# A change to a kernel

A Trainium2 kernel in Tile for eight cores. Each change is traced through the code before it is run; then its result is given, and at the end why.

## The inputs

From the reference program:

~~~python
kernel_name = 'mk_conv_attn_hybrid_d2_conv_nhwc768_r4_fec9df'
~~~

The reference program's inputs, by name, type and shape, before any split over the cores:

~~~text
x: bfloat16 [4, 16, 16, 192]
L0_conv_gate_w: bfloat16 [8, 192]
L0_conv_fc1_w: bfloat16 [8, 512, 192]
L0_conv_fc1_b: bfloat16 [8, 512]
L0_conv_fc2_w: bfloat16 [8, 192, 512]
L0_conv_fc2_b: bfloat16 [8, 192]
L0_conv_w1_w: bfloat16 [512, 192]
L0_conv_w1_b: bfloat16 [512]
L0_conv_w3_w: bfloat16 [512, 192]
L0_conv_w3_b: bfloat16 [512]
L0_conv_w2_w: bfloat16 [192, 512]
L0_conv_w2_b: bfloat16 [192]
L1_attn_w_qkv: bfloat16 [576, 192]
L1_attn_w_out: bfloat16 [192, 192]
L1_attn_b_out: bfloat16 [192]
L1_ffn_w_gate: bfloat16 [192, 16]
L1_ffn_expert_bias: bfloat16 [16]
L1_ffn_wg: bfloat16 [16, 192, 384]
L1_ffn_wu: bfloat16 [16, 192, 384]
L1_ffn_wd: bfloat16 [16, 384, 192]
L1_ffn_swg: bfloat16 [192, 384]
L1_ffn_swu: bfloat16 [192, 384]
L1_ffn_swd: bfloat16 [384, 192]
~~~

## The kernel

This version passes the check below.

~~~python
import numpy as np
import ml_dtypes
from concourse import mybir
import concourse.bass as bass
from concourse.libnrt import PhysicalAddress
from concourse.masks import make_identity
from concourse.replica_groups import get_dma_mask_from_physical, logical_to_physical_core_id
F32 = mybir.dt.float32
BF = mybir.dt.bfloat16
HF = mybir.dt.float16
ACT = mybir.ActivationFunctionType
ALU = mybir.AluOpType
AX = mybir.AxisListType
PE_POOL = mybir.EngineType.Pool
GROUPS = [list(range(8))]
LN2_A, LN2_B = 1.1142578125, 0.6220703125
def input_shard_spec():
    b = ("core_a", "core_b")
    return {
        "x": (b, None, None, None),
        "L0_conv_fc1_w": ("hbm", None, None),
        "L0_conv_fc1_b": ("hbm", None),
        "L0_conv_fc2_w": ("hbm", None, None),
        "L0_conv_fc2_b": ("hbm", None),
        "L0_conv_w1_w": ("hbm", None),
        "L0_conv_w1_b": ("hbm",),
        "L0_conv_w3_w": ("hbm", None),
        "L0_conv_w3_b": ("hbm",),
        "L0_conv_w2_w": (None, "hbm"),
    }
PLAN = (
    "e1 D0 m2 e2 v0 D1 m3 x0 D2 e3 T0 m4 x1 c0 f2 D3 e4 T1 P0 m5 x2 c1 f2 D4 e5 T2 P1 c2 f2 D5 x3 T3 P2 c3 f2 x4 T4 P3 c4 f2"
    " P4 n0 f3 x5 T5 c5 P5 n1"
)
def pair_matrices():
    m = np.zeros((64, 2, 128), np.float32)
    for p in range(64):
        for q in range(128):
            if p // 2 == (q % 64) // 2:
                m[p, 0, q] = 0.5
                m[p, 1, q] = 0.5 if p % 2 == 0 else -0.5
    return m
def kernel(tc, ins, outs):
    nc = tc.nc
    same = (np.arange(128)[:, None] % 32) == (np.arange(128)[None, :] % 32)
    mask_np = np.concatenate([same * 1.0, same * -LN2_B], 1).astype(np.float16)
    pm_dram = nc.inline_tensor(pair_matrices().reshape(64, 256))
    mask_dram = nc.inline_tensor(mask_np)
    with tc.sbuf_pool(name="sb", bufs=1) as sb, tc.sbuf_pool(name="rot", bufs=3) as rot:
        rcv = sb.tile([128, 2, 2, 192], F32, name="rcv")
        oall = sb.tile([128, 8, 192], BF, name="oall")
        warm = sb.tile([128, 512], BF, name="warm")
        nc.vector.memset(warm[:], 0.0)
        nc.vector.memset(oall[:], 0.0)
        with tc.collective(
            replica_groups=GROUPS, shared_outs=[rcv[:], oall[:]], sems=2
        ) as cc:
            with tc.manual_schedule():
                body(tc, nc, cc, sb, rot, ins, outs, rcv, oall, pm_dram, mask_dram, warm)
def body(tc, nc, cc, sb, rot, ins, outs, rcv, oall, pm_dram, mask_dram, warm):
    V, S, T, G = nc.vector, nc.scalar, nc.tensor, nc.gpsimd
    x16 = sb.tile([128, 2, 192], BF, name="x16")
    nc.sync.dma_start(
        out=x16[:], in_=ins["x"].rearrange("o h w c -> (o h w) c").rearrange("(p j) c -> p j c", j=2)
    )
    w13 = sb.tile([128, 2, 2, 192], BF, name="w13")
    S.dma_start(out=w13[:, 0], in_=ins["L0_conv_w1_w"].rearrange("(p i) c -> p i c", i=2))
    S.dma_start(out=w13[:, 1], in_=ins["L0_conv_w3_w"].rearrange("(p i) c -> p i c", i=2))
    pm = sb.tile([64, 2, 128], F32, name="pm")
    nc.sync.dma_start(out=pm[:], in_=pm_dram[:, :].rearrange("p (a b) -> p a b", a=2))
    w2a = sb.tile([128, 256], BF, name="w2a")
    w2b = sb.tile([64, 256], BF, name="w2b")
    S.dma_start(out=w2a[:], in_=ins["L0_conv_w2_w"][0:128, :])
    S.dma_start(out=w2b[:], in_=ins["L0_conv_w2_w"][128:192, :])
    S.preload_act_table(ACT.Gelu)
    wf1 = sb.tile([128, 4, 4, 192], BF, name="wf1")
    wf2a = sb.tile([128, 4, 512], BF, name="wf2a")
    wf2b = sb.tile([128, 2, 512], BF, name="wf2b")
    b1 = sb.tile([128, 4, 4], BF, name="b1")
    f1w, f2w = ins["L0_conv_fc1_w"], ins["L0_conv_fc2_w"]
    for pr in range(2):
        es = slice(2 * pr, 2 * pr + 2)
        for e in (2 * pr, 2 * pr + 1):
            nc.sync.dma_start(out=wf1[:, e], in_=f1w[e].rearrange("(p i) c -> p i c", i=4))
        nc.sync.dma_start(out=wf2a[:, es], in_=f2w[es, 0:128, :].rearrange("e c i -> c e i"))
        for a in range(2):
            nc.sync.dma_start(out=wf2b[64 * a : 64 * a + 64, pr], in_=f2w[2 * pr + a, 128:192, :])
    ident = sb.tile([128, 128], BF, name="ident")
    make_identity(nc, ident[:])
    mhalf = sb.tile([128, 1], F32, name="mhalf")
    G.memset(mhalf[:], -0.5)
    epst = sb.tile([128, 1], F32, name="epst")
    G.memset(epst[:], 1e-5)
    waug = sb.tile([128, 2, 5], HF, name="waug")
    G.memset(waug[:], 0.5)
    pid = G.partition_id()
    gw = sb.tile([8, 192], BF, name="gw")
    G.dma_start(out=gw[0:4], in_=ins["L0_conv_gate_w"][bass.ds((pid % 2) * 4, 4), :])
    G.dma_start(out=gw[4:8], in_=ins["L0_conv_gate_w"][bass.ds(4 - (pid % 2) * 4, 4), :])
    b13 = sb.tile([128, 2, 2], BF, name="b13")
    G.dma_start(out=b13[:, 0], in_=ins["L0_conv_w1_b"].rearrange("(p i) -> p i", i=2))
    G.dma_start(out=b13[:, 1], in_=ins["L0_conv_w3_b"].rearrange("(p i) -> p i", i=2))
    identh = sb.tile([128, 128], HF, name="identh")
    V.tensor_copy(out=identh[:], in_=ident[:])
    identl = sb.tile([128, 128], HF, name="identl")
    V.tensor_scalar(out=identl[:], in0=ident[:], scalar1=LN2_A, scalar2=None, op0=ALU.mult)
    def tr2(out, lo, hi=None, ident=ident):
        hi = lo if hi is None else hi
        p = lo.shape[0]
        T.transpose(out[0:64], lo, ident[0:p, 0:p])
        T.transpose(out[64:128], hi, ident[0:p, 0:p])
    z = sb.tile([128, 2, 192], F32, name="z")
    wqkT = sb.tile([128, 3, 2, 8, 32], BF, name="wqkT")
    vv = sb.tile([128, 2, 12, 17], HF, name="vv")
    wvT = sb.tile([128, 3, 96], BF, name="wvT")
    woT = sb.tile([96, 2, 192], BF, name="woT")
    with tc.psum_pool(name="psA", bufs=2) as pa:
        def dummies(n, ps):
            for _ in range(n):
                T.matmul(ps[:, 0:512], lhsT=warm[:, 0:128], rhs=warm[:], start=True, stop=True)
        dps = pa.tile([128, 512], F32, name="dps", tag="o")
        dummies(5, dps)
        gps = pa.tile([128, 4], F32, name="gps", tag="o")
        xTl = pa.tile([64, 3, 256], BF, name="xTl", tag="fb")
        for k in range(3):
            for j in range(2):
                T.transpose(xTl[:, k, j * 128 : j * 128 + 128], x16[:, j, k::3], ident[:])
        xTp = pa.tile([128, 3, 256], BF, name="xTp", tag="fa")
        for k in range(3):
            for j in range(2):
                tr2(xTp[:, k, j * 128 : j * 128 + 128], x16[:, j, k::3])
        st6 = sb.tile([64, 2, 6], F32, name="st6")
        mv = sb.tile([64, 2], F32, name="mv")
        xflat = xTl[:].rearrange("p k t -> p (k t)")
        for h in range(2):
            V.bn_stats(out=st6[:, h, :], in_=xflat[:, 384 * h : 384 * h + 384])
        V.bn_aggr(out=mv[:], in_=st6[:].rearrange("p a b -> p (a b)"))
        def tr_batch(items):
            ps = pa.tile([128, 8, 128], BF, name="tps", tag="tp")
            for n, a in enumerate(items):
                if isinstance(a, tuple):
                    tr2(ps[:, n, :], *a)
                else:
                    T.transpose(ps[:, n, :], a, ident[:])
            return ps
        def pk(ap, k):
            return ap.rearrange("p a c -> p (a c)")[:, k::3]
        w13T = sb.tile([128, 2, 3, 128], BF, name="w13T")
        ps = tr_batch([pk(w13[:, g], k) for g in range(2) for k in range(3)])
        S.copy(out=w13T[:].rearrange("p g k c -> p (g k) c"), in_=ps[:, 0:6, :])
        T.matmul(gps[:, 1:2], lhsT=pm[:, 0, :], rhs=epst[0:64], start=True, stop=False, skip_group_check=True)
        T.matmul(gps[:, 0:2], lhsT=pm[:, 0, :], rhs=mv[:, 0:2], start=False, stop=True, skip_group_check=True)
        T.matmul(gps[:, 2:3], lhsT=pm[:, 1, :], rhs=mv[:, 0:1], start=False, stop=True, skip_group_check=True)
        gr = sb.tile([128, 1], F32, name="gr")
        gs = sb.tile([128, 3], F32, name="gs")
        V.tensor_copy(out=gs[:], in_=gps[:, 0:3])
        V.scalar_tensor_tensor(out=gr[:], in0=gs[:, 2:3], scalar=gs[:, 2:3], in1=gs[:, 1:2], op0=ALU.mult, op1=ALU.add)
        rs = sb.tile([128, 1], F32, name="rs")
        G.tensor_tensor(out=rs[:], in0=gr[:], in1=mhalf[:], op=ALU.pow)
        G.dma_start(out=b1[:], in_=ins["L0_conv_fc1_b"].rearrange("e (p i) -> p e i", i=4))
        bb = sb.tile([5, 192], BF, name="bb")
        G.dma_start(out=bb[0:4], in_=ins["L0_conv_fc2_b"][:, :])
        G.dma_start(out=bb[4:5], in_=ins["L0_conv_w2_b"][:].unsqueeze(0))
        maskt = sb.tile([128, 256], HF, name="maskt")
        G.dma_start(out=maskt[:], in_=mask_dram[:, :])
        bo = sb.tile([128, 192], BF, name="bo")
        G.dma_start(out=bo[:], in_=ins["L1_attn_b_out"][:].partition_broadcast(128))
        wgt = sb.tile([64, 3, 16], BF, name="wgt")
        G.dma_start(out=wgt[:], in_=ins["L1_ffn_w_gate"].rearrange("(p k) e -> p k e", k=3))
        eb = sb.tile([128, 16], BF, name="eb")
        G.dma_start(out=eb[:], in_=ins["L1_ffn_expert_bias"][:].partition_broadcast(128))
        G.memset(wqkT[:], 0.0)
        G.memset(vv[:, :, :, 16:17], 1.0)
        f1T = sb.tile([128, 4, 6, 128], BF, name="f1T")
        f2T = sb.tile([128, 4, 4, 192], BF, name="f2T")
        def ev(eng, out, in_):
            if eng is S:
                S.copy(out=out, in_=in_)
            else:
                V.tensor_copy(out=out, in_=in_)
        def prep1(x, e):
            ps = tr_batch([pk(wf1[:, x, 2 * i : 2 * i + 2], k) for i in range(2) for k in range(3)])
            ev(e, f1T[:, x], ps[:, 0:6])
        def prep3(pr, e):
            es = slice(2 * pr, 2 * pr + 2)
            ps = tr_batch([wf2b[:, pr, ic::4] for ic in range(4)])
            ev(e, f2T[:, es, :, 128:192], ps[:, 0:4, :].rearrange("p i (e c) -> p e i c", e=2))
        def prep4(pr, e):
            es = slice(2 * pr, 2 * pr + 2)
            ps = tr_batch([wf2a[:, e_, ic::4] for e_ in (2 * pr, 2 * pr + 1) for ic in range(4)])
            ev(e, f2T[:, es, :, 0:128], ps[:].rearrange("p (e i) c -> p e i c", e=2))
        prep1(0, S)
        w2T = sb.tile([128, 2, 192], BF, name="w2T")
        gwT = sb.tile([64, 3, 8], BF, name="gwT")
        ps = pa.tile([128, 512], BF, name="tps2", tag="o")
        for ic in range(2):
            T.transpose(ps[:, 192 * ic : 192 * ic + 128], w2a[:, ic::2], ident[:])
            T.transpose(ps[:, 192 * ic + 128 : 192 * ic + 192], w2b[:, ic::2], ident[0:64, 0:64])
        prep1(1, S)
        for k in range(3):
            T.transpose(ps[0:64, 384 + 8 * k : 392 + 8 * k], gw[:, k::3], ident[0:8, 0:8])
        dps = pa.tile([128, 512], F32, name="dps2", tag="fb")
        dummies(5, dps)
        xnT = sb.tile([128, 3, 256], HF, name="xnT")
        for k in range(3):
            V.tensor_scalar(
                out=xnT[:, k, :], in0=xTp[:, k, :], scalar1=gs[:, 0:1], scalar2=rs[:],
                op0=ALU.subtract, op1=ALU.mult,
            )
        V.tensor_copy(out=gwT[:].rearrange("p a c -> p (a c)"), in_=ps[0:64, 384:408])
        V.tensor_copy(out=w2T[:].rearrange("p a c -> p (a c)"), in_=ps[:, 0:384])
        hs = sb.tile([128, 2, 256], HF, name="hs")
        pgu = [pa.tile([128, 2, 256], F32, name=f"pgu{a}", tag="f" + "ab"[a]) for a in range(2)]
        for g in range(2):
            for k in range(3):
                for a in range(2):
                    T.matmul(pgu[a][:, g], lhsT=w13T[64 * a : 64 * a + 64, g, k], rhs=xnT[64 * a : 64 * a + 64, k],
                             start=(k == 0), stop=(k == 2))
        lgp = pa.tile([128, 2, 8], F32, name="lgp", tag="o")
        for j in range(2):
            for k in range(3):
                T.matmul(
                    lgp[:, j, :], lhsT=xnT[0:64, k, j * 128 : j * 128 + 128], rhs=gwT[:, k, :],
                    start=(k == 0), stop=(k == 2),
                )
        gg = sb.tile([128, 2, 256], HF, name="gg")
        for ic in range(2):
            S.activation(out=gg[:, ic], in_=pgu[ic][:, 0], func=ACT.Gelu, bias=b13[:, 0, ic : ic + 1])
        hh = [sb.tile([128, 4, 256], HF, name=f"hh{e}") for e in range(4)]
        def fc1(e):
            pp = [pa.tile([128, 2, 256], F32, name=f"pf{a}", tag="f" + "ab"[a]) for a in range(2)]
            for i in range(2):
                for k in range(3):
                    for a in range(2):
                        T.matmul(
                            pp[a][:, i], lhsT=f1T[64 * a : 64 * a + 64, e, i * 3 + k],
                            rhs=xnT[64 * a : 64 * a + 64, k], start=(k == 0), stop=(k == 2),
                        )
            return pp
        def gelu(e, pp):
            for i in range(2):
                for a in range(2):
                    ic = 2 * i + a
                    S.activation(out=hh[e][:, ic], in_=pp[a][:, i], func=ACT.Gelu, bias=b1[:, e, ic : ic + 1])
        w8 = sb.tile([128, 2, 8], F32, name="w8")
        pos = {}
        def fc2(e, acc=True):
            po = pos[e] = pa.tile([128, 2, 192], F32, name="po", tag="o")
            for j in range(2):
                for ic in range(4):
                    T.matmul(po[:, j], lhsT=hh[e][:, ic, j * 128 : j * 128 + 128], rhs=f2T[:, e, ic],
                             start=(ic == 0), stop=(ic == 3))
            if acc:
                fc2_acc(e)
        def fc2_acc(e):
            po = pos.pop(e)
            for j in range(2):
                V.scalar_tensor_tensor(
                    out=z[:, j], in0=po[:, j], scalar=w8[:, j, e : e + 1], in1=z[:, j],
                    op0=ALU.mult, op1=ALU.add,
                )
        lg = sb.tile([128, 2, 8], F32, name="lg")
        V.tensor_copy(out=lg[:], in_=lgp[:])
        pp0 = fc1(0)
        m8 = sb.tile([128, 2, 8], F32, name="m8")
        nm = sb.tile([128, 2], F32, name="nm")
        th = sb.tile([128, 2, 8], F32, name="th")
        ge = sb.tile([128, 2, 8], F32, name="ge")
        for j in range(2):
            V.max(out=m8[:, j, :], in_=lg[:, j, :])
        for j in range(2):
            V.tensor_scalar(out=nm[:, j : j + 1], in0=m8[:, j, 0:1], scalar1=m8[:, j, 1:2], scalar2=-0.5,
                            op0=ALU.add, op1=ALU.mult)
        for j in range(2):
            V.tensor_scalar(out=ge[:, j], in0=lg[:, j], scalar1=m8[:, j, 1:2], scalar2=0.5,
                            op0=ALU.is_ge, op1=ALU.mult)
        for ic in range(2):
            V.scalar_tensor_tensor(
                out=hs[:, ic], in0=pgu[ic][:, 1], scalar=b13[:, 1, ic : ic + 1], in1=gg[:, ic],
                op0=ALU.add, op1=ALU.mult,
            )
        gelu(0, pp0)
        for j in range(2):
            S.activation(out=th[:, j, :], in_=lg[:, j, :], func=ACT.Tanh, bias=nm[:, j : j + 1], scale=1.0)
        prep3(0, V)
        prep4(0, V)
        pp1 = fc1(1)
        gelu(1, pp1)
        for j in range(2):
            V.scalar_tensor_tensor(out=w8[:, j], in0=th[:, j], scalar=1.0, in1=ge[:, j], op0=ALU.add, op1=ALU.mult)
        V.tensor_copy(out=waug[:, :, 0:4], in_=w8[:, :, 0:4])
        prep1(2, V)
        po = pa.tile([128, 2, 192], F32, name="po", tag="o")
        for j in range(2):
            for ic in range(2):
                T.matmul(po[:, j], lhsT=hs[:, ic, j * 128 : j * 128 + 128], rhs=w2T[:, ic],
                         start=(ic == 0 and j == 0), stop=False, skip_group_check=True)
        prep1(3, V)
        pp2 = fc1(2)
        gelu(2, pp2)
        wTp = pa.tile([5, 2, 128], HF, name="wTp", tag="tp")
        for j in range(2):
            T.transpose(wTp[:, j, :], waug[:, j, :], identh[:])
        wT = sb.tile([5, 2, 128], HF, name="wT")
        V.tensor_copy(out=wT[:], in_=wTp[:])
        fc2(0, False)
        for j in range(2):
            T.matmul(po[:, j], lhsT=wT[:, j, :], rhs=bb[:], start=False, stop=True, skip_group_check=True)
        V.scalar_tensor_tensor(out=z[:], in0=x16[:], scalar=0.5, in1=po[:], op0=ALU.mult, op1=ALU.add)
        fc2_acc(0)
        pp3 = fc1(3)
        gelu(3, pp3)
        prep3(1, V)
        prep4(1, V)
        fc2(1)
        fc2(2)
        fc2(3)
        wqk_n = sb.tile([96, 2, 2, 192], BF, name="wqk_n")
        wv_n = sb.tile([96, 2, 192], BF, name="wv_n")
        wo_n = sb.tile([96, 2, 192], BF, name="wo_n")
        wqkv = ins["L1_attn_w_qkv"]
        nc.sync.dma_start(out=wqk_n[:], in_=wqkv[0:384, :].rearrange("(m b r) c -> r m b c", m=2, b=2))
        nc.sync.dma_start(out=wv_n[:], in_=wqkv[384:576, :].rearrange("(b r) c -> r b c", b=2))
        nc.sync.dma_start(out=wo_n[:], in_=ins["L1_attn_w_out"].rearrange("(b r) c -> r b c", b=2))
        NE = 17
        wgu = sb.tile([128, NE, 3, 384], BF, name="wgu")
        wd = sb.tile([128, NE, 3, 192], BF, name="wd")
        nc.sync.dma_start(out=wgu[0:64, 16], in_=ins["L1_ffn_swg"].rearrange("(p k) i -> p k i", k=3))
        nc.sync.dma_start(out=wgu[64:128, 16], in_=ins["L1_ffn_swu"].rearrange("(p k) i -> p k i", k=3))
        nc.sync.dma_start(out=wd[:, 16], in_=ins["L1_ffn_swd"].rearrange("(p k) c -> p k c", k=3))
        for e in range(0, 16, 4):
            if e == 4:
                late = []
            for o in range(2):
                es = slice(e + o, e + o + 3, 2)
                h0, h1 = slice(0, 64), slice(64, 128)
                hg, hu = (h0, h1) if o == 0 else (h1, h0)
                d = nc.sync.dma_start(out=wgu[hg, es], in_=ins["L1_ffn_wg"][es].rearrange("e (p k) i -> p e k i", k=3))
                if e == 4 and o == 0:
                    late.append(d)
                nc.sync.dma_start(out=wgu[hu, es], in_=ins["L1_ffn_wu"][es].rearrange("e (p k) i -> p e k i", k=3))
            es = slice(e, e + 4)
            nc.sync.dma_start(out=wd[:, es], in_=ins["L1_ffn_wd"][es].rearrange("e (p k) c -> p e k c", k=3))
        id96 = ident[0:96, 0:96]
        ps = pa.tile([128, 6, 96], BF, name="tpq", tag="tp")
        for m in range(2):
            for k in range(3):
                T.transpose(ps[:, m * 3 + k, :], pk(wqk_n[:, m], k), id96)
        for m in range(2):
            S.activation(
                out=wqkT[:, :, m, 0:6, 0:16],
                in_=ps[:, 3 * m : 3 * m + 3, :].rearrange("p k (h d) -> p k h d", h=6),
                func=ACT.Copy, scale=(0.25, 1.0)[m],
            )
        ps = pa.tile([128, 3, 96], BF, name="tpv", tag="tp")
        for k in range(3):
            T.transpose(ps[:, k], pk(wv_n[:], k), id96)
        S.copy(out=wvT[:], in_=ps[:])
        ps = pa.tile([96, 2, 192], BF, name="tpo", tag="tp")
        for b in range(2):
            for c in range(2):
                T.transpose(ps[:, c, b * 96 : b * 96 + 96], wo_n[:, b, c * 96 : c * 96 + 96], id96)
        S.copy(out=woT[:], in_=ps[:])
        S.preload_act_table_set("natural_log_exp_and_others")
        dps = pa.tile([128, 512], F32, name="dps", tag="o")
        dummies(10, dps)
    for arm in tc.SwitchCoreId([PE_POOL], n=128):
        j = arm.logical % 2
        me, peer = arm.pa.pnc, arm.pa.pnc ^ 1
        tr = []
        for n, (dst, core) in enumerate([(1, peer), (1, peer), (0, me), (0, me)]):
            slot = n % 2
            dj = j if core == me else 1 - j
            tile_ = dj if slot == 0 else 1 - dj
            tr.append(
                bass.RemoteDMATransfer(
                    dma_engine_mask=0xF << (4 * n),
                    srcs=[z[:, tile_, :]],
                    dsts=[bass.Dst(rcv[:, dst, slot, :], rid=arm.pa.rid, pnc=core, write_sem=cc.sems[0].sem)],
                    alu_op=bass.HOSTGEN_ALU_COPY,
                )
            )
        cc.remote_dma_fused(tr)
    cc.wait_inc(cc.sems[0], 16, acquire=[rcv[:]])
    with tc.psum_pool(name="psB", bufs=1) as pb:
        SC = {}
        zz = [pb.tile([128, 512], F32, name=f"z{a}") for a in range(2)]
        z0, z1 = zz[0][:], zz[1][:]
        t = [sb.tile([128, 192], F32, name=f"t{s}") for s in range(2)]
        xn = [sb.tile([128, 192], HF, name=f"xn{s}") for s in range(2)]
        st2 = sb.tile([128, 2, 6], F32, name="st2")
        mv2 = sb.tile([128, 2, 2], F32, name="mv2")
        lnv = sb.tile([128, 2], F32, name="lnv")
        rs2 = sb.tile([128, 2], F32, name="rs2")
        t0 = V.tensor_tensor(out=t[0][:], in0=rcv[:, 0, 0], in1=rcv[:, 1, 0], op=ALU.add)
        tc.add_manual_dep(
            late[0].ins, t0.ins.name,
            mybir.DependencyInfo(mybir.DependencyClass.Sync, mybir.DependencyReason.DATA),
            reason="bulk weight loads follow the pair exchange",
        )
        G.tensor_tensor(out=t[1][:], in0=rcv[:, 0, 1], in1=rcv[:, 1, 1], op=ALU.add)
        for s in range(2):
            V.bn_stats(out=st2[:, s, :], in_=t[s][:])
            V.bn_aggr(out=mv2[:, s, :], in_=st2[:, s, :])
            S.activation(out=lnv[:, s : s + 1], in_=mv2[:, s, 1:2], func=ACT.Ln, bias=epst[:])
            S.activation(out=rs2[:, s : s + 1], in_=lnv[:, s : s + 1], func=ACT.Exp, scale=-0.5)
        xaT = sb.tile([128, 3, 256], HF, name="xaT")
        for s in range(2):
            xap = zz[s][:].bitcast(HF)[:, 0:384].rearrange("p (k c) -> p k c", k=3)
            V.tensor_scalar(out=xn[s][:], in0=t[s][:], scalar1=mv2[:, s, 0:1], scalar2=rs2[:, s : s + 1],
                            op0=ALU.subtract, op1=ALU.mult)
            for k in range(3):
                tr2(xap[:, k], xn[s][:, k::3], ident=identh)
        for s in range(2):
            xap = zz[s][:].bitcast(HF)[:, 0:384].rearrange("p (k c) -> p k c", k=3)
            ev((V, S)[s], xaT[:, :, 128 * s : 128 * s + 128], xap)
        tb = sb.tile([128, 192], F32, name="tb")
        G.tensor_tensor(out=tb[:], in0=t[0][:], in1=bo[:], op=ALU.add)
        q0T = [sb.tile([128, 128], HF, name=f"q0T{a}") for a in range(2)]
        k0T = [sb.tile([128, 256], HF, name=f"k0T{a}") for a in range(2)]
        qk1T = [sb.tile([128, 384], HF, name=f"qk1T{a}") for a in range(2)]
        kps = [pb.tile([128, 256], F32, name=f"kp{a}", tag=f"S{2 + a}") for a in range(2)]
        qk1p = [pb.tile([128, 384], F32, name=f"qkp{a}", tag=f"S{4 + a}") for a in range(2)]
        def qk(m, w, dst):
            for k in range(3):
                for a in range(2):
                    rows = slice(64 * a, 64 * a + 64)
                    T.matmul(dst[a], lhsT=wqkT[rows, k, m, 4 * w : 4 * w + 4].rearrange("p h d -> p (h d)"),
                             rhs=xaT[rows, k, 0 : (256 if m else 128)], start=(k == 0), stop=(k == 2))
        def scores(g):
            SC[g] = pb.tile([128, 2, 256], F32, name=f"S{g}", tag=f"S{g}")
            i = g % 4
            rows = slice(32 * i, 32 * i + 16)
            for u in range(2):
                q_, k_ = (q0T[u][rows], k0T[u][rows]) if g < 4 else (qk1T[u][rows, 0:128], qk1T[u][rows, 128:384])
                T.matmul(SC[g][:, u], lhsT=q_, rhs=k_, start=(u == 0), stop=False, skip_group_check=True)
            T.matmul(SC[g][:, :, 0:128], lhsT=identl[:], rhs=maskt[:, 128:256].unsqueeze(1).to_broadcast([128, 2, 128]),
                     start=False, stop=True, skip_group_check=True)
        def fill(n, tag):
            fp = pb.tile([128, 512], F32, name="fill", tag=tag)
            for _ in range(n):
                T.matmul(fp[:], lhsT=warm[:, 0:128], rhs=warm[:], start=True, stop=True)
        vps = [z0[:, 0:192], z1[:, 0:192]]
        ops = z1[:, 256:460].rearrange("p (h d) -> p h d", h=12)
        head_of = [0, 6, 1, 7, 2, 8, 3, 9, 4, 10, 5, 11]
        nm1 = sb.tile([128, 12], F32, name="nm1")
        sm1 = sb.tile([128, 12], F32, name="sm1")
        sm = sb.tile([128, 12], F32, name="sm")
        r1 = sb.tile([128, 12], F32, name="r1")
        nr1 = sb.tile([128, 12], F32, name="nr1")
        E = [sb.tile([128, 2, 256], HF, name=f"E{g}") for g in range(6)]
        U = [sb.tile([128, 2, 256], HF, name=f"U{g}") for g in range(6)]
        P = [sb.tile([128, 2, 256], HF, name=f"P{g}") for g in range(6)]
        PT = [sb.tile([128, 4, 128], HF, name=f"PT{g}") for g in range(6)]
        pool_scaled = [True, True, True, True, True, False]
        def st_max(g):
            V.tensor_reduce(out=nm1[:, 2 * g : 2 * g + 2], in_=SC[g][:], axis=AX.X, op=ALU.max, negate=True)
        def st_exp(g):
            for i in range(2):
                h = 2 * g + i
                S.activation(out=E[g][:, i], in_=SC[g][:, i], func=ACT.Exp,
                             bias=nm1[:, h : h + 1], accum_out=sm1[:, h : h + 1])
        def st_sum(g):
            hs_ = slice(2 * g, 2 * g + 2)
            for i in range(2):
                h = 2 * g + i
                mx = rot.tile([128, 128], HF, name="mx")
                V.tensor_tensor_reduce(out=mx[:], in0=E[g][:, i, 0:128], in1=maskt[:, 0:128], scale=1.0,
                                       scalar=sm1[:, h : h + 1], op0=ALU.mult, op1=ALU.add,
                                       accum_out=sm[:, h : h + 1])
            V.reciprocal(out=r1[:, hs_], in_=sm[:, hs_])
            if pool_scaled[g]:
                for i in range(2):
                    h = 2 * g + i
                    G.tensor_scalar(out=U[g][:, i], in0=E[g][:, i], scalar1=r1[:, h : h + 1],
                                    scalar2=r1[:, h : h + 1], op0=ALU.mult, op1=ALU.subtract)
            else:
                V.tensor_scalar(out=nr1[:, hs_], in0=r1[:, hs_], scalar1=-1.0, scalar2=None, op0=ALU.mult)
        def st_exp2(g):
            if pool_scaled[g]:
                S.activation(out=P[g][:], in_=U[g][:], func=ACT.Exp)
            else:
                for i in range(2):
                    h = 2 * g + i
                    S.activation(out=P[g][:, i], in_=E[g][:, i], func=ACT.Exp, bias=nr1[:, h : h + 1],
                                 scale=r1[:, h : h + 1])
        def st_pv(g):
            bank = (z0, ptb[:])[g % 2]
            ptp = bank.bitcast(HF)[:, 0:512].rearrange("p (n c) -> p n c", n=4)
            for i in range(2):
                for s in range(2):
                    T.transpose(ptp[:, 2 * i + s], P[g][:, i, s * 128 : s * 128 + 128], identh[:])
            return ptp
        def st_ev(g):
            V.tensor_copy(out=PT[g][:], in_=ptps[g])
        def st_pv2(g):
            for i in range(2):
                h = head_of[2 * g + i]
                for s in range(2):
                    T.matmul(ops[:, h], lhsT=PT[g][:, 2 * i + s], rhs=vv[:, s, h],
                             start=(s == 0), stop=(s == 1))
        qk(0, 0, [z0[:, 0:128], z1[:, 0:128]])
        qk(0, 1, [p[:, 0:128] for p in qk1p])
        for a in range(2):
            V.tensor_copy(out=q0T[a][:], in_=zz[a][:, 0:128])
        qk(1, 0, [p[:] for p in kps])
        S.copy(out=k0T[0][:], in_=kps[0][:])
        V.tensor_copy(out=k0T[1][:], in_=kps[1][:])
        qk(1, 1, [p[:, 128:384] for p in qk1p])
        for a in range(2):
            S.copy(out=qk1T[a][:], in_=qk1p[a][:])
        fill(2, "S1")
        for g in range(4):
            scores(g)
        st_max(0)
        st_exp(0)
        st_max(1)
        for s in range(2):
            for k in range(3):
                for a in range(2):
                    T.matmul(vps[a][:, s * 96 : s * 96 + 96], lhsT=xaT[64 * a : 64 * a + 64, k, s * 128 : s * 128 + 128],
                             rhs=wvT[64 * a : 64 * a + 64, k], start=(k == 0), stop=(k == 2))
        scores(4)
        scores(5)
        ptb = pb.tile([128, 512], F32, name="ptb", tag="S0")
        ptps = {}
        def vv_evac(_):
            for a in range(2):
                V.tensor_copy(out=vv[:, :, 6 * a : 6 * a + 6, 0:16],
                              in_=vps[a].rearrange("p (s h d) -> p s h d", s=2, h=6))
        def st_tr(g):
            ptps[g] = st_pv(g)
        r2 = sb.tile([128, 12], F32, name="r2")
        ao = sb.tile([128, 192], HF, name="ao")
        ops2, r22 = ops.rearrange("p (a h) d -> p a h d", a=2), r2[:].rearrange("p (a h) -> p a h", a=2)
        ao2 = ao[:].rearrange("p (a h d) -> p a h d", a=2, h=6)
        def normalize(part):
            hs_ = (slice(0, 5), slice(5, 6))[part]
            V.reciprocal(out=r22[:, :, hs_], in_=ops2[:, :, hs_, 16])
            V.tensor_tensor(out=ao2[:, :, hs_], in0=ops2[:, :, hs_, 0:16],
                            in1=r22[:, :, hs_].unsqueeze(3).to_broadcast([128, 2, 5 - 4 * part, 16]), op=ALU.mult)
        steps = dict(f=lambda n: fill(n, "S1"), n=normalize, e=st_exp, D=st_sum, m=st_max, v=vv_evac, x=st_exp2, T=st_tr, c=st_ev, P=st_pv2)
        for w in PLAN.split():
            steps[w[0]](int(w[1:]))
        aop = zz[0][0:96].bitcast(HF)[:, 0:256].rearrange("p (c n) -> p c n", c=2)
        for c in range(2):
            T.transpose(aop[:, c], ao[:, c * 96 : c * 96 + 96], identh[:])
        aoT = sb.tile([96, 2, 128], HF, name="aoT")
        V.tensor_copy(out=aoT[:], in_=aop)
        wps = z1[:, 0:192]
        for c in range(2):
            T.matmul(wps, lhsT=aoT[:, c], rhs=woT[:, c], start=(c == 0), stop=(c == 1))
        wps2 = pb.tile([128, 512], F32, name="wps2", tag="S0")
        for _ in range(4):
            T.matmul(wps2[:], lhsT=warm[:, 0:128], rhs=warm[:], start=True, stop=True)
        t2 = sb.tile([128, 192], F32, name="t2")
        V.tensor_tensor(out=t2[:], in0=wps, in1=tb[:], op=ALU.add)
        xn3 = sb.tile([128, 192], HF, name="xn3")
        st3 = sb.tile([128, 6], F32, name="st3")
        mv3 = sb.tile([128, 3], F32, name="mv3")
        V.bn_stats(out=st3[:], in_=t2[:])
        V.bn_aggr(out=mv3[:, 0:2], in_=st3[:])
        rs3 = sb.tile([128, 1], F32, name="rs3")
        S.activation(out=mv3[:, 2:3], in_=mv3[:, 1:2], func=ACT.Ln, bias=epst[:])
        S.activation(out=rs3[:], in_=mv3[:, 2:3], func=ACT.Exp, scale=-0.5)
        S.preload_act_table(ACT.Silu)
        V.tensor_scalar(out=xn3[:], in0=t2[:], scalar1=mv3[:, 0:1], scalar2=rs3[:],
                        op0=ALU.subtract, op1=ALU.mult)
        xfp = z0.bitcast(HF)[:, 512:896].rearrange("p (k c) -> p k c", k=3)
        xfT = sb.tile([128, 3, 128], HF, name="xfT")
        for k in range(3):
            tr2(xfp[:, k], xn3[:, k::3], ident=identh)
        V.tensor_copy(out=xfT[:], in_=xfp)
        accA, accB = z0[:, 0:192], z1[:, 0:192]
        t2h = sb.tile([128, 192], BF, name="t2h")
        t2l = sb.tile([128, 192], BF, name="t2l")
        G.tensor_copy(out=t2h[:], in_=t2[:])
        G.tensor_tensor(out=t2l[:], in0=t2[:], in1=t2h[:], op=ALU.subtract)
        bc = sb.tile([128, 8, 128], HF, name="bc")
        xs = sb.tile([128, 8, 3, 128], HF, name="xs")
        order = [16] + list(range(16))
        def gu_mm(n, cs, slot):
            e = order[n]
            hg, hu = (slice(64, 128), slice(0, 64)) if e % 2 else (slice(0, 64), slice(64, 128))
            gp = pb.tile([128, 3, 128], F32, name="gp", tag=f"S{slot % 3}")
            up = pb.tile([128, 3, 128], F32, name="up", tag=f"S{3 + slot % 3}")
            for c in cs:
                for k in range(3):
                    T.matmul(gp[:, c], lhsT=wgu[hg, e, k, c::3], rhs=xfT[hg, k], start=(k == 0), stop=(k == 2))
                    T.matmul(up[:, c], lhsT=wgu[hu, e, k, c::3],
                             rhs=xfT[hu, k] if n < 3 else xs[hu, e // 2, k], start=(k == 0), stop=(k == 2))
            return gp, up
        def act(gp, cs):
            sg = rot.tile([128, 3, 128], BF, name="sg")
            S.activation(out=sg[:, cs], in_=gp[:, cs], func=ACT.Silu)
            return sg
        def mul(up, sg, cs):
            hf = rot.tile([128, 3, 128], BF, name="hf")
            V.tensor_tensor(out=hf[:, cs], in0=up[:, cs], in1=sg[:, cs], op=ALU.mult)
            return hf
        def down(n, hf, cs):
            e = order[n]
            for c in cs:
                for a, acc in ((0, accA), (1, accB)):
                    T.matmul(acc, lhsT=hf[64 * a : 64 * a + 64, c], rhs=wd[64 * a : 64 * a + 64, e, c],
                             start=(n == 0 and c == 0 and a == 1), stop=(n == 16 and c == 2), skip_group_check=True)
        C3, ALL = range(3), slice(0, 3)
        g0_, u0_ = gu_mm(0, C3, 0)
        fgp = z1[:, 256:272]
        for k in range(3):
            T.matmul(fgp, lhsT=xfT[0:64, k], rhs=wgt[:, k], start=(k == 0), stop=(k == 2))
        f8 = sb.tile([128, 8], F32, name="f8")
        fn = sb.tile([128, 1], F32, name="fn")
        ft = sb.tile([128, 16], F32, name="ft")
        fg = sb.tile([128, 16], F32, name="fg")
        cb = sb.tile([128, 16], HF, name="cb")
        fl = sb.tile([128, 16], F32, name="fl")
        V.tensor_tensor(out=fl[:], in0=fgp, in1=eb[:], op=ALU.add)
        V.max(out=f8[:], in_=fl[:])
        V.tensor_scalar(out=fn[:], in0=f8[:, 0:1], scalar1=f8[:, 1:2], scalar2=-0.5, op0=ALU.add, op1=ALU.mult)
        V.tensor_scalar(out=fg[:], in0=fl[:], scalar1=f8[:, 1:2], scalar2=0.5, op0=ALU.is_ge, op1=ALU.mult)
        g1_, u1_ = gu_mm(1, C3, 1)
        s0_ = act(g0_, ALL)
        S.activation(out=ft[:], in_=fl[:], func=ACT.Tanh, bias=fn[:], scale=1.0)
        V.scalar_tensor_tensor(out=cb[:], in0=ft[:], scalar=1.0, in1=fg[:], op0=ALU.add, op1=ALU.mult)
        h0_ = mul(u0_, s0_, ALL)
        def bcast(q, slot):
            bp = pb.tile([128, 4, 128], F32, name="bp", tag=f"S{slot}")
            m = 4 - q
            for n in range(m):
                e = 2 * (1 + 4 * q + n)
                T.matmul(bp[0:64, n], lhsT=cb[:, e + 1 : e + 2].to_broadcast([128, 64]), rhs=identh[:],
                         start=True, stop=True)
                T.matmul(bp[64:128, n], lhsT=cb[:, e : e + 1].to_broadcast([128, 64]), rhs=identh[:],
                         start=True, stop=True)
            S.copy(out=bc[:, 1 + 4 * q : 1 + 4 * q + m], in_=bp[:, 0:m])
        def scale_x(n):
            V.tensor_tensor(out=xs[:, n], in0=xfT[:], in1=bc[:, n : n + 1, :].to_broadcast([128, 3, 128]),
                            op=ALU.mult)
        bcast(0, 0)
        s1_ = act(g1_, ALL)
        scale_x(1)
        bp01 = z1[:, 0:256].rearrange("p (e c) -> p e c", e=2)
        for e in range(2):
            T.matmul(bp01[:, e], lhsT=cb[:, e : e + 1].to_broadcast([128, 128]), rhs=identh[:], start=True, stop=True)
        bc01 = sb.tile([128, 2, 128], HF, name="bc01")
        V.tensor_copy(out=bc01[:], in_=bp01)
        g2_, u2_ = gu_mm(2, C3, 2)
        bcast(1, 3)
        s2_ = act(g2_, ALL)
        def post(hf, e):
            h2 = rot.tile([128, 3, 128], BF, name="h2", bufs=2)
            V.tensor_tensor(out=h2[:], in0=hf[:], in1=bc01[:, e : e + 1].to_broadcast([128, 3, 128]), op=ALU.mult)
            return h2
        h1_ = mul(u1_, s1_, ALL)
        h1_ = post(h1_, 0)
        for a in range(2):
            T.matmul(accA, lhsT=ident[:], rhs=(t2h, t2l)[a][:], start=(a == 0), stop=False, skip_group_check=True)
        hfs = {0: h0_, 1: h1_}
        for n in range(3, 17):
            last = n == 16
            cs, sl = (range(2), slice(0, 2)) if last else (C3, ALL)
            gp, up = gu_mm(n, cs, n)
            if n == 3:
                h2_ = mul(u2_, s2_, ALL)
                hfs[2] = post(h2_, 1)
                scale_x(2)
            down(n - 3, hfs.pop(n - 3), C3) if n == 3 else None
            sg = act(gp, sl)
            hfs[n] = mul(up, sg, sl)
            if n % 2 == 1 and n < 13:
                scale_x((n + 3) // 2)
            if last:
                gp, up = gu_mm(n, range(2, 3), n + 1)
                sg = act(gp, slice(2, 3))
                hl_ = mul(up, sg, slice(2, 3))
            down(n - 2, hfs.pop(n - 2), C3)
        down(15, hfs.pop(15), C3)
        down(16, hfs.pop(16), range(2))
        down(16, hl_, range(2, 3))
        oa = sb.tile([128, 192], F32, name="oa")
        o = sb.tile([128, 192], BF, name="o")
        S.copy(out=oa[:], in_=accA)
        V.tensor_tensor(out=o[:], in0=accB, in1=oa[:], op=ALU.add)
    for arm in tc.SwitchCoreId([PE_POOL], n=256):
        lg_, r = arm.logical, arm.logical % 8
        tgt = logical_to_physical_core_id(lg_ - r, arm.node_id_4, trn_type="TRN2")
        m = get_dma_mask_from_physical(int(arm) % 128, tgt)
        m = sum(1 << i for i in [i for i in range(16) if m >> i & 1][:8])
        pa_ = PhysicalAddress.from_phys(tgt, node_id=arm.node_id_4)
        cc.remote_dma(oall[:, r, :], o[:], remote_sem=cc.sems[1], pid=pa_.pnc, routing_id=pa_.rid, dma_engine_mask=m)
        if r == 0:
            cc.wait_inc(cc.sems[1], 64, acquire=[oall[:]])
    nc.sync.dma_start(
        out=outs[0].rearrange("b h w c -> (b h w) c").rearrange("(b p j) c -> p b j c", b=4, j=2),
        in_=oall[:].rearrange("p (b j) c -> p b j c", b=4),
    )
~~~

## The check

Each version is built for the chip and then run in the instruction-level simulator with its race detector on. The run must end, and the outputs must be finite and agree with the reference within bounds. A version can fail by a data race, a semaphore race, a deadlock, NaN or inf, wrong values, a read of memory that it has not written, or a refusal by the build. The simulator fills memory that was never written with NaN and refuses most reads of bytes that still belong to an earlier tile. Tile gives a tile its slot at its first write; tiles of one tag take their slots in the order in which the code first writes them, while other ready work may be reordered; a deadlock over slots is found when the kernel is built. The race detector takes semaphore waits and drains, with what follows from them, as order. Queue order serves between TensorE's matmuls and transposes, except in the row-tile case below; on another engine it does not order a compute instruction's write after an earlier compute instruction's read, whatever the distance. It also counts as data races, when nothing orders them, two engines on one PSUM bank and 32-partition quadrant, reads included; two matmuls from different row tiles of one tiling mode into one bank and quadrant; and two Pool instructions in which different Q7 cores both read or both write the same 16 partitions, the cores being counted from each operand's start partition. A wait on an engine's compute instruction covers its earlier compute instructions. Most reads of SBUF or PSUM bytes last written under another tensor's name are refused, padding included.

## Change 1, to the kernel above

~~~diff
--- before.py
+++ after.py
@@ -29,8 +29,8 @@
         "L0_conv_w2_w": (None, "hbm"),
     }
 PLAN = (
-    "e1 D0 m2 e2 v0 D1 m3 x0 D2 e3 T0 m4 x1 c0 f2 D3 e4 T1 P0 m5 x2 c1 f2 D4 e5 T2 P1 c2 f2 D5 x3 T3 P2 c3 f2 x4 T4 P3 c4 f2"
-    " P4 n0 f3 x5 T5 c5 P5 n1"
+    "e1 D0 m2 e2 v0 D1 m3 x0 D2 e3 T0 m4 x1 c0 D3 e4 T1 f2 P0 m5 x2 c1 D4 e5 T2 f2 P1 c2 D5 x3 T3 f2 P2 c3 x4 T4 f2 P3 c4"
+    " P4 n0 x5 T5 c5 P5 n1"
 )
 def pair_matrices():
     m = np.zeros((64, 2, 128), np.float32)
@@ -363,7 +363,7 @@
         S.copy(out=woT[:], in_=ps[:])
         S.preload_act_table_set("natural_log_exp_and_others")
         dps = pa.tile([128, 512], F32, name="dps", tag="o")
-        dummies(10, dps)
+        dummies(8, dps)
     for arm in tc.SwitchCoreId([PE_POOL], n=128):
         j = arm.logical % 2
         me, peer = arm.pa.pnc, arm.pa.pnc ^ 1
@@ -404,6 +404,12 @@
             V.bn_aggr(out=mv2[:, s, :], in_=st2[:, s, :])
             S.activation(out=lnv[:, s : s + 1], in_=mv2[:, s, 1:2], func=ACT.Ln, bias=epst[:])
             S.activation(out=rs2[:, s : s + 1], in_=lnv[:, s : s + 1], func=ACT.Exp, scale=-0.5)
+        def log_mask(g):
+            SC[g] = pb.tile([128, 2, 256], F32, name=f"S{g}", tag=f"S{g}")
+            T.matmul(SC[g][:, :, 0:128], lhsT=identl[:], rhs=maskt[:, 128:256].unsqueeze(1).to_broadcast([128, 2, 128]),
+                     start=True, stop=False, skip_group_check=True)
+        for g in range(4):
+            log_mask(g)
         xaT = sb.tile([128, 3, 256], HF, name="xaT")
         for s in range(2):
             xap = zz[s][:].bitcast(HF)[:, 0:384].rearrange("p (k c) -> p k c", k=3)
@@ -419,8 +425,8 @@
         q0T = [sb.tile([128, 128], HF, name=f"q0T{a}") for a in range(2)]
         k0T = [sb.tile([128, 256], HF, name=f"k0T{a}") for a in range(2)]
         qk1T = [sb.tile([128, 384], HF, name=f"qk1T{a}") for a in range(2)]
-        kps = [pb.tile([128, 256], F32, name=f"kp{a}", tag=f"S{2 + a}") for a in range(2)]
-        qk1p = [pb.tile([128, 384], F32, name=f"qkp{a}", tag=f"S{4 + a}") for a in range(2)]
+        kps = [pb.tile([128, 256], F32, name=f"kp{a}", tag=f"S{4 + a}") for a in range(2)]
+        qk1p = [z[:, 128:512] for z in (z0, z1)]
         def qk(m, w, dst):
             for k in range(3):
                 for a in range(2):
@@ -428,14 +434,11 @@
                     T.matmul(dst[a], lhsT=wqkT[rows, k, m, 4 * w : 4 * w + 4].rearrange("p h d -> p (h d)"),
                              rhs=xaT[rows, k, 0 : (256 if m else 128)], start=(k == 0), stop=(k == 2))
         def scores(g):
-            SC[g] = pb.tile([128, 2, 256], F32, name=f"S{g}", tag=f"S{g}")
             i = g % 4
             rows = slice(32 * i, 32 * i + 16)
             for u in range(2):
                 q_, k_ = (q0T[u][rows], k0T[u][rows]) if g < 4 else (qk1T[u][rows, 0:128], qk1T[u][rows, 128:384])
-                T.matmul(SC[g][:, u], lhsT=q_, rhs=k_, start=(u == 0), stop=False, skip_group_check=True)
-            T.matmul(SC[g][:, :, 0:128], lhsT=identl[:], rhs=maskt[:, 128:256].unsqueeze(1).to_broadcast([128, 2, 128]),
-                     start=False, stop=True, skip_group_check=True)
+                T.matmul(SC[g][:, u], lhsT=q_, rhs=k_, start=False, stop=True, skip_group_check=True)
         def fill(n, tag):
             fp = pb.tile([128, 512], F32, name="fill", tag=tag)
             for _ in range(n):
@@ -446,8 +449,7 @@
         nm1 = sb.tile([128, 12], F32, name="nm1")
         sm1 = sb.tile([128, 12], F32, name="sm1")
         sm = sb.tile([128, 12], F32, name="sm")
-        r1 = sb.tile([128, 12], F32, name="r1")
-        nr1 = sb.tile([128, 12], F32, name="nr1")
+        rr = sb.tile([128, 6, 2, 2], F32, name="rr")
         E = [sb.tile([128, 2, 256], HF, name=f"E{g}") for g in range(6)]
         U = [sb.tile([128, 2, 256], HF, name=f"U{g}") for g in range(6)]
         P = [sb.tile([128, 2, 256], HF, name=f"P{g}") for g in range(6)]
@@ -468,22 +470,19 @@
                 V.tensor_tensor_reduce(out=mx[:], in0=E[g][:, i, 0:128], in1=maskt[:, 0:128], scale=1.0,
                                        scalar=sm1[:, h : h + 1], op0=ALU.mult, op1=ALU.add,
                                        accum_out=sm[:, h : h + 1])
-            V.reciprocal(out=r1[:, hs_], in_=sm[:, hs_])
+            V.reciprocal(out=rr[:, g, 0], in_=sm[:, hs_])
+            V.tensor_scalar(out=rr[:, g, 1], in0=rr[:, g, 0], scalar1=-1.0, scalar2=None, op0=ALU.mult)
             if pool_scaled[g]:
                 for i in range(2):
-                    h = 2 * g + i
-                    G.tensor_scalar(out=U[g][:, i], in0=E[g][:, i], scalar1=r1[:, h : h + 1],
-                                    scalar2=r1[:, h : h + 1], op0=ALU.mult, op1=ALU.subtract)
-            else:
-                V.tensor_scalar(out=nr1[:, hs_], in0=r1[:, hs_], scalar1=-1.0, scalar2=None, op0=ALU.mult)
+                    G.tensor_scalar(out=U[g][:, i], in0=E[g][:, i], scalar1=rr[:, g, 0, i : i + 1],
+                                    scalar2=rr[:, g, 1, i : i + 1], op0=ALU.mult, op1=ALU.add)
         def st_exp2(g):
             if pool_scaled[g]:
                 S.activation(out=P[g][:], in_=U[g][:], func=ACT.Exp)
             else:
                 for i in range(2):
-                    h = 2 * g + i
-                    S.activation(out=P[g][:, i], in_=E[g][:, i], func=ACT.Exp, bias=nr1[:, h : h + 1],
-                                 scale=r1[:, h : h + 1])
+                    S.activation(out=P[g][:, i], in_=E[g][:, i], func=ACT.Exp, bias=rr[:, g, 1, i : i + 1],
+                                 scale=rr[:, g, 0, i : i + 1])
         def st_pv(g):
             bank = (z0, ptb[:])[g % 2]
             ptp = bank.bitcast(HF)[:, 0:512].rearrange("p (n c) -> p n c", n=4)
@@ -500,28 +499,29 @@
                     T.matmul(ops[:, h], lhsT=PT[g][:, 2 * i + s], rhs=vv[:, s, h],
                              start=(s == 0), stop=(s == 1))
         qk(0, 0, [z0[:, 0:128], z1[:, 0:128]])
-        qk(0, 1, [p[:, 0:128] for p in qk1p])
+        qk(1, 0, [p[:] for p in kps])
         for a in range(2):
             V.tensor_copy(out=q0T[a][:], in_=zz[a][:, 0:128])
-        qk(1, 0, [p[:] for p in kps])
         S.copy(out=k0T[0][:], in_=kps[0][:])
         V.tensor_copy(out=k0T[1][:], in_=kps[1][:])
+        qk(0, 1, [p[:, 0:128] for p in qk1p])
         qk(1, 1, [p[:, 128:384] for p in qk1p])
         for a in range(2):
-            S.copy(out=qk1T[a][:], in_=qk1p[a][:])
-        fill(2, "S1")
+            S.copy(out=qk1T[a][:], in_=qk1p[a])
         for g in range(4):
             scores(g)
         st_max(0)
         st_exp(0)
         st_max(1)
+        for g in (4, 5):
+            log_mask(g)
+        for g in (4, 5):
+            scores(g)
         for s in range(2):
             for k in range(3):
                 for a in range(2):
                     T.matmul(vps[a][:, s * 96 : s * 96 + 96], lhsT=xaT[64 * a : 64 * a + 64, k, s * 128 : s * 128 + 128],
                              rhs=wvT[64 * a : 64 * a + 64, k], start=(k == 0), stop=(k == 2))
-        scores(4)
-        scores(5)
         ptb = pb.tile([128, 512], F32, name="ptb", tag="S0")
         ptps = {}
         def vv_evac(_):
~~~

### Trace

1. The diff, hunk by hunk.
 - `PLAN`: the `f2` tokens move behind `T1`..`T4`, and the old `f2` before `P4` and `f3` go. Tag S1.
 - `dummies(8, dps)`: two fewer warm matmuls, psA tag "o".
 - `log_mask(g)`: new. It takes tile `S{g}` and writes columns 0:128 and 256:384 with `start=True`. It runs for g=0..3 before `xaT`.
 - `kps` moves from tags S2/S3 to S4/S5. `qk1p` becomes columns 128:512 of z0/z1.
 - `scores` loses its tile and mask matmul, and uses `start=False`.
 - `rr` [128,6,2,2] replaces `r1` and `nr1`. The Pool op becomes mult/add with a negated reciprocal.
 - The qk order changes, `fill(2,"S1")` goes, and groups 4 and 5 get `log_mask` and `scores` before the vps matmuls.

2. PLAN, run by hand: `... x0 D2 e3 T0 m4 x1 c0 D3 e4 T1 f2 P0 ... c1 D4 e5 T2 f2 P1 c2 D5 x3 T3 ...`. T0, T2, T4 use z0, and T1, T3, T5 use `ptb`.
 - Does any transpose overwrite a bank before its copy is listed? c0 precedes T2, c1 precedes T3, c2 precedes T4, c3 precedes T5.
 - Each `P` follows its `c`: c0 before P0, c4 before P4, c5 before P5. `v0` precedes `P0`, so `vv` is written. `n0` reads heads 0..4 and 6..10, finished by P4; `n1` follows P5.
 - The first `fill` needs SC[1] free. Its readers are `st_max(1)` and `e1`, both listed before the first `f2`, so the slot comes free without needing anything behind the fill.

3. Slots in psB: z0, z1 and S0..S5 are eight one-bank slots, which is the whole 16 KiB per partition.
 - S0: SC[0], ptb, wps2, then the expert tiles.
 - S1: SC[1], fills, expert tiles.
 - S4 and S5: kp0/kp1, then SC[4]/SC[5].
 - Can the early `log_mask(0..3)` block? They need psA banks released; psA's readers are ScalarE and VectorE instructions earlier in the code, none waiting on TensorE work behind `log_mask`.
 - `log_mask(4)` needs `S.copy(out=k0T[0][:], in_=kps[0][:])` and group 5 needs the VectorE copy of `kps[1]`. Both are listed earlier, and depend only on `qk(1, 0, ...)`, already issued. No cycle.

4. Operands of the early mask: `identl` is written by `V.tensor_scalar` and `maskt` by `G.dma_start(out=maskt[:], in_=mask_dram[:, :])`, full width, long before. Tile supplies the waits. The pattern is 2×128 columns, 256 of them, within one 2 KiB bank.

5. Does the mask survive until the scores, and is the sum right? The Trainium skill's page "PSUM — Partial Sum Buffer" says `first_mm` clears the bits of the whole bank over the quadrants written, and that a matmul without it adds where a bit is set and overwrites where clear.
 - `log_mask(0)` leaves bits set on 0:128 and 256:384, and clear on 128:256 and 384:512.
 - `scores(0)`, u=0, writes 0:256: it adds on 0:128 and overwrites 128:256. u=1 writes 256:512: it adds on 256:384 and overwrites the rest. All 512 columns are defined, so `st_max` and `st_exp` read no stale bytes.
 - Does another `start=True` hit S0..S3 in between? The transposes and qk(0,·) go to z0/z1, `kps` is now S4/S5, and the fill on S1 is removed. Nothing does.
 - For g=4 and 5, `kps` is complete and copied before `log_mask` clears the bits; its stale columns 128:256 are then overwritten by `scores`.
 - The value is unchanged: the same product `identl` × mask is added, only earlier in the fp32 sum.

6. Row tiles. `scores(g)` uses rows 32i..32i+15; `log_mask` uses all 128 rows. Is that two row tiles in one bank?
 - The conflict is between different row tiles of one tiling mode. The full-array mask is another mode, and both score matmuls of one g use the same row tile.
 - scores(0..3) now run back to back on row tiles 0, 32, 64, 96, but into four banks S0..S3. Groups 4 and 5 use rows 0 and 32, into S4 and S5.

7. qk's loop sends a=0 to z0 and a=1 to z1 for every call but `qk(1, 0, ...)`, which sends them to kp0 and kp1, and vps does likewise with z0 and z1; each bank keeps one 64-row tile.
 - `qk(0,1)` writes z0[:,128:256] while `V.tensor_copy(out=q0T[a][:], in_=zz[a][:, 0:128])` reads the same bank. Does that collide? Tile serialises two engines on one bank within a tensor, and both are accesses to `z0`, so the matmul waits for the read.
 - `start=True` of qk(0,1) clears bits but not data, and q0 is already complete. qk(1,1) clears again after the qk(0,1) group has ended; its columns 256:512 do not overlap 128:256.

8. vps writes z0/z1 columns 0:192, overlapping qk1p's 128:192. The reader `S.copy(out=qk1T[a][:], in_=qk1p[a])` is earlier in the code on the same tensors, so the overwrite waits. `scores(4)` and `scores(5)` read only the SBUF copies. `qk1p[a]` is already an access pattern of [128,384], matching `qk1T`; the comprehension's `z` does not replace the outer `z`.

9. Do the ScalarE and VectorE queues hold those copies behind something TensorE needs? On ScalarE: k0T[0], qk1T[0], qk1T[1], then `st_exp(0)`. On VectorE: q0T, k0T[1], then `st_max`. Every copy precedes the first score consumer. No loop.

10. `rr`. `V.reciprocal` writes `rr[:, g, 0]`, [128,2], from `sm[:, hs_]`, also [128,2]. The next `V.tensor_scalar` reads it and writes `rr[:, g, 1]`, on the same engine back to back; Tile's tracked read-after-write dependency supplies the wait.
 - The Pool op reads both [128,1] fp32 scalars, one dtype, all from SBUF: E·r + (−r), equal to the old E·r − r. All operands start at partition 0, so the Q7 cores keep their own partitions.
 - Group 5 uses bias `rr[:,5,1,i]` and scale `rr[:,5,0,i]`, written in D5 before x5. `h` remains defined where the `mx` loop needs it; no reader of `r1` or `nr1` is left.

11. psA bytes under psB names: every psB tile is written before it is read, with `st_max` the only whole-bank read of SC, covered in step 5. Fewer dummies and fills only change timing.

12. Weighing: no fault was found. The riskiest access is the `start=False` score matmul onto a mask laid down well before; the `kps` move to S4/S5 together with `start=True` in `log_mask` closes it. Next is qk1p sharing banks with q0, closed by Tile's same-bank serialisation. The forecast is that the version should pass.

Verdict before the run: it passes the check (chance of passing: 87 in 100).

### Result

The version passed the check.

## Why change 1 passed

A near version produced NaN or inf:

~~~text
concourse.bass_interp.WorkerFailure: Worker process crashed during simulation: 1 (exit code 1), 2 (exit code 1), 3 (exit code 1), 4 (exit code 1), 5 (exit code 1), 6 (exit code 1), 7 (exit code 1), 8 (exit code 1)
Worker 1 raised bass_rust.NonfiniteError: r2_840 has 3072 nonfinite elements, 15%
(The other workers' errors are in this exception's `raised`, and on stderr.)
~~~

From that version to this one:

~~~diff
--- before.py
+++ after.py
@@ -31,5 +31,5 @@
 PLAN = (
     "e1 D0 m2 e2 v0 D1 m3 x0 D2 e3 T0 m4 x1 c0 D3 e4 T1 f2 P0 m5 x2 c1 D4 e5 T2 f2 P1 c2 D5 x3 T3 f2 P2 c3 x4 T4 f2 P3 c4"
-    " n0 x5 T5 P4 c5 P5 n1"
+    " P4 n0 x5 T5 c5 P5 n1"
 )
 def pair_matrices():
~~~

It holds because every softmax denominator is written before it is inverted. `normalize(0)` takes `hs_ = slice(0, 5)` in both halves, so it reads heads 0..4 and 6..10. By `head_of`, group 4 writes heads 4 and 10. Tile tracks reads against earlier writes in code order, so `P4 n0` makes the reciprocal wait for `st_pv2(4)`; `P5 n1` does the same for heads 5 and 11.

The near version's ` n0 x5 T5 P4 c5 P5 n1` reads heads 4 and 10 first. Those bytes are not NaN: `ops` is `z1[:, 256:460]`, inside the columns 256:512 that `qk(1, 1, ...)` filled with keys through `qk1p`. `G.memset(wqkT[:], 0.0)` and the copy into `0:6, 0:16` leave keys on only two blocks of 16 of the 128 partitions, so 96 hold zero, whose reciprocal is inf.

The message fits: the broadcast of `r22` spans 128·2·5·16 = 20480 elements, and 96·2·16 = 3072 are nonfinite, 15%. It names `r2`, not the heads; the counts give two heads on 96 partitions, and `P4`, the only token that moved, makes them heads 4 and 10. The deciding rule comes from the code: program order in `PLAN` defines which value Tile's read must see.

The trace in hindsight. The forecast was right. Step 2 decided it: "`n0` reads heads 0..4 and 6..10, finished by P4; `n1` follows P5", which the near version's run confirms. Step 8 checked the overlap of `vps` with `qk1p` at columns 128:192, but no step noted that `ops`, columns 256:460, lies over the old keys in 256:512; an early read there meets stale zeros. The pass settles, for the simulator, the doubts on slots (3), the preloaded mask (5), row tiles (6) and shared z0/z1 banks (7); it settles nothing about the chip.

To carry over. When a hand-written step list is reordered, map each consumer's slice to the steps that write it. Where the accumulator lies over older data of the same tile, an early read returns that data, and its zeros become inf under a reciprocal.
